# A change to a kernel

A Trainium2 kernel in Tile for eight cores. Each change is traced through the code before it is run; then its result is given, and at the end why.

## The inputs

From the reference program:

~~~python
kernel_name = 'mk_seq_postln_d2_jaxref_r8_4a9e5d'
~~~

The reference program's inputs, by name, type and shape, before any split over the cores:

~~~text
L0_attn_x: bfloat16 [2, 1024, 128]
L0_attn_Wq: bfloat16 [128, 128]
L0_attn_Wk: bfloat16 [128, 128]
L0_attn_Wv: bfloat16 [128, 128]
L0_ffn_router_w: bfloat16 [128, 8]
L0_ffn_w1: bfloat16 [8, 128, 512]
L0_ffn_b1: bfloat16 [8, 512]
L0_ffn_w2: bfloat16 [8, 512, 128]
L0_ffn_b2: bfloat16 [8, 128]
L1_attn_Wq: bfloat16 [128, 16, 64]
L1_attn_Wkv_down: bfloat16 [128, 32]
L1_attn_Wk_up: bfloat16 [32, 16, 64]
L1_attn_Wv_up: bfloat16 [32, 16, 64]
L1_attn_Wout: bfloat16 [16, 64, 128]
L1_ffn_gate_w: bfloat16 [8, 128]
L1_ffn_gate_b: bfloat16 [8]
L1_ffn_w1: bfloat16 [8, 512, 128]
L1_ffn_b1: bfloat16 [8, 512]
L1_ffn_w2: bfloat16 [8, 128, 512]
L1_ffn_b2: bfloat16 [8, 128]
~~~

## The kernel

This version passes the check below. Parts that the changes do not touch are left out, as marked.

~~~python
import numpy as np
import ml_dtypes
import concourse.bass as bass
from concourse import mybir
from concourse.masks import make_identity
BF = mybir.dt.bfloat16
HF = mybir.dt.float16
F32 = mybir.dt.float32
U32 = mybir.dt.uint32
ALU = mybir.AluOpType
ACTF = mybir.ActivationFunctionType
AX = mybir.AxisListType
GROUP = [list(range(8))]
P = 128
# ... lines 15 to 33 left out
def core_table():
    rows = []
    for c in range(8):
# ... lines 37 to 45 left out
        rows.append(np.concatenate([m1, w], axis=1))
    return np.concatenate(rows, axis=0).astype(ml_dtypes.bfloat16)
class Lazy:
    def __init__(self, tile, steps=(), cols=None):
        self.tile, self.steps, self.cols = tile, steps, cols
    def __getitem__(self, key):
        cols = None
        if self.cols is not None and not self.steps:
            ks = key if isinstance(key, tuple) else (key,)
            cols = 1
            for k, n in zip(list(ks)[1:] + [slice(None)] * (len(self.tile.shape) - len(ks)), self.tile.shape[1:]):
                cols *= len(range(*k.indices(n))) if isinstance(k, slice) else 1
        return Lazy(self.tile, self.steps + (("__getitem__", (key,), {}),), cols)
    def _step(self, name, args, kw):
        return Lazy(self.tile, self.steps + ((name, args, kw),), self.cols if name == "rearrange" else None)
    def rearrange(self, *args, **kw):
        return self._step("rearrange", args, kw)
    def get(self):
        v = self.tile.real
        for name, args, kw in self.steps:
# ... lines 66 to 73 stand in the diff
    def __init__(self, rec, name):
        self.rec, self.name = rec, name
    def __getattr__(self, method):
        return lambda *args, **kw: self.rec.add(self.name, method, args, kw)
class Op:
# ... lines 79 to 85 stand in the diff
        self.writer, self.readers = {}, {}
        for e in ("tensor", "scalar", "vector", "gpsimd", "sync"):
            setattr(self, e, Engine(self, e))
    @staticmethod
# ... lines 90 to 95 left out
    def size(a):
        if isinstance(a, Lazy):
            return a.cols or 0
        n = 1
        for d in a.shape[1:]:
            n *= d
        return n
    def cost(self, eng, method, outs, ins, kw):
        real = [a for a in outs + ins if not isinstance(a, Lazy)]
        n = max([self.size(a) for a in (ins if method in ("tensor_reduce", "bn_stats") else real)] or [0])
        if eng == "tensor":
            f32 = any(a.dtype == F32 for a in real)
            if method == "transpose":
                return 130.0 if f32 else 66.0
            n = self.size(ins[1])
            if f32:
                return 240.0
            if n < 64:
                return 26.0 if self.size(ins[0]) == P else 49.0
            return n * 0.514
        psum = any(isinstance(a, Lazy) for a in outs + ins)
        if eng == "scalar":
            extra = sum(93 for k in ("bias", "scale", "accum_out") if self.is_ap(kw.get(k)))
            return (51 if psum else 93) + 0.834 * n + extra
        if eng == "gpsimd":
            if method == "memset":
                return 28 + 0.84 * n
            return 123 + n * (0.83 if len(ins) < 2 else 5.0 if method == "tensor_scalar" else 1.85)
# ... lines 124 to 127 left out
        half = all(a.dtype in (BF, HF) for a in real if self.size(a) > 8)
        if method == "scalar_tensor_tensor":
            return 129 + 1.04 * n
        if method == "tensor_scalar":
            return (129 if len([a for a in ins if self.is_ap(a)]) > 1 else 70) + (0.26 if half and not psum else 1.04) * n
        if psum:
            f32 = any(a.tile.dt == F32 for a in outs + ins if isinstance(a, Lazy))
# ... lines 135 to 137 left out
    def add(self, eng, method, args, kw):
        outs = [kw[k] for k in ("out", "accum_out") if k in kw]
# ... lines 140 to 142 left out
        ins = [a for a in pos if self.is_ap(a)]
# ... lines 144 to 147 left out
        self.op(eng, fire, [self.key(a) for a in ins] + [a.tensor.name for a in self.also], [self.key(a) for a in outs], self.cost(eng, method, outs, ins, kw))
    def op(self, eng, fire, reads, writes, cost, lat=0.0):
        o = Op()
        o.n, o.eng, o.fire, o.cost, o.lat = len(self.ops), eng, fire, cost, lat
        o.deps, o.users, o.ready, o.start = {}, [], 0.0, None
        o.banks = {k for k in list(reads) + list(writes) if isinstance(k, Bank)}
        def after(p, raw):
            if p is not o:
                if p.eng != eng or p.lat:
                    d = p.lat + self.CROSS[p.eng]
                elif eng == "tensor" or not raw:
# ... lines 159 to 162 left out
        for k in reads:
            o.ready = max(o.ready, self.arrive.get(k, 0.0))
# ... lines 165 to 167 left out
            self.readers.setdefault(k, []).append(o)
        for k in writes:
# ... lines 170 to 172 left out
            for p in self.writer.get(k, []):
                after(p, False)
                if p.eng != eng:
                    same.append(p)
            self.writer[k] = [o]
            self.readers[k] = []
        for k in o.banks:
            k.left += 1
        self.ops.append(o)
    def schedule(self):
        ops = self.ops
        for o in ops:
            for p, d in o.deps.items():
                ops[p].users.append((o, d))
        for o in reversed(ops):
            o.prio = o.cost + max([u.prio + d for u, d in o.users] or [0.0])
            o.left = len(o.deps)
        free = {e: 0.0 for e in self.CROSS}
        slots = {t: [None] * n for t, n in self.SLOTS.items()}
        ready = {e: [o for o in ops if o.eng == e and not o.left] for e in free}
        order = []
        def slot_time(o):
            at, use = 0.0, {}
# ... lines 196 to 210 stand in the diff
            for e, queue in ready.items():
                for o in queue:
                    s = slot_time(o)
                    if s is None:
                        continue
                    at = max(free[e], o.ready, s[0])
                    k = (at, -o.prio)
# ... lines 218 to 225 stand in the diff
            if o.eng == "tensor" and at < 5000.0:
                o.cost *= 1.6
            free[o.eng] = at + o.cost
            for b in o.banks:
                b.left -= 1
                b.done = max(b.done, at + o.cost + self.CROSS[o.eng])
            for u, d in o.users:
                u.ready = max(u.ready, at + o.cost + d)
                u.left -= 1
                if not u.left:
                    ready[u.eng].append(u)
            order.append(o)
        return order
    def issue(self, order, pools, warm):
        busy, held = 0.0, {}
        for o in order:
            for b in o.banks:
                b.left += 1
        for o in order:
            gap = o.start - busy
            if o.eng == "tensor" and gap > 250:
                idle = [(b.done if b else 0.0, tag, i) for tag, n in self.SLOTS.items() for i in range(n)
                        for b in [held.get((tag, i))] if b is None or (b.left == 0 and b.done < busy + 60)]
                if idle:
                    _, tag, i = min(idle)
                    self.extra = getattr(self, "extra", 0) + 1
                    shape = [P, 2, 512] if tag == "S" else [P, 512]
                    ps = pools[tag].tile(shape, F32, name=f"warm_{self.extra}", tag=f"{tag}{i}")
# ... lines 254 to 261 stand in the diff
            o.fire()
class Direct:
    def __init__(self, nc):
        self.nc = nc
    def __getattr__(self, name):
        return getattr(self.nc, name)
    def op(self, eng, fire, *args):
        fire()
class Kernel:
# ... lines 271 to 295 stand in the diff
        self.nc.also = ()
    def _mm(self, out, lhsT, rhs, start, stop, skip):
        return self.nc.tensor.matmul(out, lhsT=lhsT, rhs=rhs, start=start, stop=stop, skip_group_check=skip)
    def warm(self, ps, n):
        for _ in range(n):
            self.real.tensor.matmul(ps, lhsT=self.zz[:, 0:P], rhs=self.zz[:, 0:P], start=True, stop=True)
    def copy(self, eng, out, in_):
        if eng == "a":
            self.nc.scalar.copy(out, in_)
        elif eng == "v":
# ... lines 306 to 308 left out
    def load(self):
        nc, ins, t = self.nc, self.ins, self.t
        nc = self.real
        def ld(out, in_, at=0.0):
            nc.sync.dma_start(out=out, in_=in_)
            self.nc.arrive[out.tensor.name] = max(self.nc.arrive.get(out.tensor.name, 0.0), 1000.0 * at)
        x = ins["L0_attn_x"]
        self.zz = t([P, 512], BF, "zz")
        nc.vector.memset(self.zz[:], 0.0)
        self.xk = [t([P, 4, P], BF, "xk") for _ in range(2)]
        xr = x[0].rearrange("(h p m) d -> h p m d", p=P, m=4)
        self.wqkv = [t([P, P], BF, "wqkv") for _ in range(3)]
        ld(out=self.xk[0][:], in_=xr[0], at=3.3)
        nc.scalar.dma_start(out=self.wqkv[0][:], in_=ins["L0_attn_Wq"][:, :])
        nc.scalar.dma_start(out=self.wqkv[1][:], in_=ins["L0_attn_Wk"][:, :])
        self.nc.arrive[self.wqkv[0].tensor.name], self.nc.arrive[self.wqkv[1].tensor.name] = 3000.0, 3700.0
        ld(out=self.xk[1][:], in_=xr[1], at=3.9)
# ... lines 326 to 331 left out
        ld(out=self.cc[:], in_=core[bass.ds(pid * P, P), :], at=4.4)
        self.m1, self.w3 = self.cc[:, 0:32], self.cc[:, 32:56]
        ld(out=self.wqkv[2][:], in_=ins["L0_attn_Wv"][:, :], at=4.9)
        self.b1p = [t([P, 512], BF, "b1p") for _ in range(2)]
        self.b2p = [t([P, P], BF, "b2p") for _ in range(2)]
# ... lines 337 to 340 left out
        ld(out=self.wq1[:], in_=ins["L1_attn_Wq"].rearrange("d h k -> d (h k)"), at=5.3)
        self.wkv1 = t([32, 2, P], BF, "wkv1")
        ld(out=self.wkv1[:, 0, :], in_=ins["L1_attn_Wk_up"].rearrange("c h k -> c (h k)"), at=5.9)
# ... lines 344 to 346 left out
        self.rw = t([P, 8], BF, "rw")
# ... lines 348 to 360 left out
        self.kvd = t([P, 32], BF, "kvd")
# ... lines 362 to 365 left out
        ld(out=self.w2s[:], in_=ins["L1_ffn_w2"][0], at=14.6)
        self.gw = t([8, P], BF, "gw")
        ld(out=self.gw[:], in_=ins["L1_ffn_gate_w"][:, :], at=14.7)
        self.gb = t([1, 8], BF, "gb")
        ld(out=self.gb[:], in_=ins["L1_ffn_gate_b"][:].unsqueeze(0), at=14.8)
        ld(out=self.b1p[1][0:8, :], in_=ins["L1_ffn_b1"][:, :], at=14.9)
        ld(out=self.b2p[1][0:8, :], in_=ins["L1_ffn_b2"][:, :], at=15.0)
    def consts(self):
        nc, t = self.nc, self.t
        self.real.scalar.preload_act_table_set("natural_log_exp_and_others")
# ... lines 376 to 378 left out
        self.ident = self.identb[:]
        self.identh = t([P, P], HF, "identh")
        make_identity(nc, self.identh[:])
        self.identf = t([P, P], F32, "identf")
        make_identity(nc, self.identf[:])
# ... lines 384 to 390 left out
        self.onesb = t([P, P], BF, "onesb")
        nc.vector.memset(self.onesb[:], 1.0)
# ... lines 393 to 396 left out
    def table(self):
# ... lines 398 to 403 left out
        for e in range(8):
            nc.vector.tensor_scalar(self.tbl[:, e, :], self.identh[:], float(e + 1), -1.0, op0=ALU.mult, op1=ALU.add)
    def consts2(self):
        nc, t = self.nc, self.t
        self.KT, self.V = [], []
        for tt in range(2):
            KT = [t([P, 4, P], HF, "KT") for _ in range(4)]
            for k in KT:
                nc.gpsimd.memset(k[:], 0.0)
            V = t([P, 4, 33], BF, "V")
# ... lines 414 to 425 stand in the diff
        nc.gpsimd.memset(self.owner[:], 1.0)
        for sign, base in ((1, 0), (-1, 63)):
            nc.gpsimd.affine_select(out=self.owner[:], in_=self.owner[:], pattern=[[sign, 512]], compare_op=ALU.is_ge, fill=0.0,
                                    base=base, channel_multiplier=-64 * sign)
        self.first = t([P, 8], HF, "first")
        nc.gpsimd.tensor_scalar(self.first[:], self.iota8[:], 0.5, None, op0=ALU.mult)
        self.rwf = t([P, 8], F32, "rwf")
        nc.gpsimd.tensor_copy(self.rwf[:], self.rw[:])
        self.upperh = t([P, P], HF, "upperh")
        nc.gpsimd.tensor_copy(self.upperh[:], self.upper)
        self.revh = t([P, P], HF, "revh")
# ... lines 437 to 443 stand in the diff
            o = 256 * h
            nc.tensor.transpose(pw[0:64, o:o + 128], self.wq1[:, k], self.ident)
            nc.tensor.transpose(pw[0:64, o + 128:o + 160], self.wkv1[:, 0, k], self.ident[0:32, 0:32])
# ... lines 447 to 458 stand in the diff
                self.mm(po[q:q + 32, 0:128], wt[:, h, 160:192], self.wo1[:, h, :])
        wvo = t([P, P], HF, "wvo")
        nc.scalar.copy(wvo[:], po[:, 0:128])
        yield
        self.wqk = t([P, 8, 64], HF, "wqkall")
        self.wvoall = t([P, 8, P], HF, "wvoall")
        self.allgather("aw", [(self.wqk, wqk[:]), (self.wvoall, wvo[:])])
# ... lines 466 to 470 left out
            r = slice(64 * s, 64 * s + 64)
            self.nc.gpsimd.tensor_copy(self.wv4[r], wvp[r, s])
    def ffn1_weights(self):
        nc, t = self.nc, self.t
# ... lines 475 to 500 stand in the diff
        yield
    def ffn1_send(self, after):
        self.allgather("w1", [(self.wall1, self.w1p[:])], [after])
        self.allgather("w2", [(self.wall2, self.w2p[:])], [after])
# ... lines 505 to 513 left out
    def allgather(self, stream, pairs, after=()):
        def fire():
            outs = [e[:] for e, _ in pairs]
            with self.tc.collective(replica_groups=GROUP, shared_outs=outs, sems=1, stream=stream) as cc:
                (recv,) = cc.sems
                for e, src in pairs:
                    cc.remote_dma_broadcast_einops(e[:], src, remote_sem=recv, repeat="R p f -> S p R f")
                cc.wait_inc(recv, 16 * len(pairs), acquire=outs)
        size = sum(8 * 2 * src.shape[0] * src.shape[1] for _, src in pairs)
        self.nc.op("gpsimd", fire, [src.tensor.name for _, src in pairs] + list(after), [e.tensor.name for e, _ in pairs], 300.0, 650.0 + size / 360.0)
    def ln_stats(self, z):
# ... lines 525 to 527 left out
        mv = t([P, 2], F32, "mv")
        nc.vector.bn_aggr(mv[:], st[:])
        return mv
    def ln_rstd(self, mv):
        nc = self.nc
        rs = self.t([P, 1], F32, "rs")
        nc.scalar.activation(rs[:], mv[:, 1:2], ACTF.Ln, bias=self.eps[:])
        nc.scalar.activation(rs[:], rs[:], ACTF.Exp, scale=-0.5)
        return rs
    def ln_apply(self, z, mv, rs, out):
        self.nc.vector.tensor_scalar(out, z[:], mv[:, 0:1], rs[:], op0=ALU.subtract, op1=ALU.mult)
    def g_lnroute(self, key, z, res):
        nc, t = self.nc, self.t
        wf, swn = self.router[key[0]]
        ps = self.psM()
        nc.tensor.transpose(ps[:, 0:P], z[:], self.identf[:])
# ... lines 544 to 548 left out
        mv = t([P, 2], F32, "mv")
        nc.vector.bn_aggr(mv[:], st[:])
        pl = self.psM()
        self.mm(pl[:, 0:8], zf[:], wf[:])
        yield
        rs = self.ln_rstd(mv)
        lg = t([P, 8], F32, "lg")
        nc.vector.scalar_tensor_tensor(lg[:], swn[:], mv[:, 0:1], pl[:, 0:8], op0=ALU.mult, op1=ALU.add)
        yield
        if key[0] == 1:
            nc.vector.scalar_tensor_tensor(lg[:], lg[:], rs[:], self.gbb[:], op0=ALU.mult, op1=ALU.add)
# ... lines 560 to 566 left out
        layer, tt = key
# ... lines 568 to 570 left out
        self.ln_apply(z, mv, rs, x16[:])
        x = t([P, P], F32, "x")
        nc.gpsimd.tensor_scalar(x[:], z[:], mv[:, 0:1], rs[:], op0=ALU.subtract, op1=ALU.mult)
        res.update(x=x, x16=x16, ix=ix)
        yield
        if layer == 0:
            nmx = t([P, 1], F32, "nmx")
            nc.vector.tensor_scalar(nmx[:], mx[:, 0:1], -1.0, rs[:], op0=ALU.mult, op1=ALU.mult)
            ex = t([P, 8], F32, "ex")
            es = t([P, 1], F32, "es")
            nc.scalar.activation(ex[:], lg[:], ACTF.Exp, bias=nmx[:], scale=rs[:], accum_out=es[:])
            nc.vector.reciprocal(self.gate[:, tt:tt + 1], es[:])
            yield
        pc = self.psM()
# ... lines 585 to 587 left out
        self.mm(pc[:, 0:8], self.ones[:], self.first[:], start=False, stop=True)
        own = t([P, 8], F32, "own")
        slot = t([P, 1], F32, "slot")
        nc.vector.scalar_tensor_tensor(own[:], pc[:, 0:8], 1.0, oh, op0=ALU.mult, op1=ALU.mult, accum_out=slot[:])
# ... lines 592 to 603 stand in the diff
        xd = [t([P, 256], HF, "xd") for _ in range(2)]
        for half in range(2):
            ps = self.psM()
            for k in (1, 0):
# ... lines 608 to 614 stand in the diff
        h = [t([P, 512], HF, "h") for _ in range(4)]
        for c in range(4):
            for e in range(8):
                self.mm(banks[c][:, 64 * e:64 * e + 64], self.w1c(layer, e, c), xd[e // 4][:, 64 * (e % 4):64 * (e % 4) + 64], start=False, stop=(e == 7), skip=True)
            if c % 2 == 0:
                nc.scalar.activation(h[c][:], banks[c], ACTF.Relu)
            else:
                nc.vector.tensor_scalar(h[c][:], banks[c], 0.0, None, op0=ALU.max)
        yield
        selT = [t([P, 4, P], HF, "selT") for _ in range(2)]
        for k in range(2):
            ps = self.psM(HF)
            for s in range(4):
                nc.tensor.transpose(ps[:, s * P:(s + 1) * P], sel[k][:, s * P:(s + 1) * P], self.identh[:])
            self.copy("va"[k], selT[k][:], ps[:, 0:512].rearrange("p (s n) -> p s n", s=4))
        Y = [t([P, 2, P], HF, "Y") for _ in range(2)]
        ps = [self.psM() for _ in range(2)]
# ... lines 632 to 641 left out
        for k in range(2):
            py = self.psM()
# ... lines 644 to 647 left out
    def masks(self, r):
# ... lines 649 to 651 left out
        r["dg"] = t([P, 8, P], HF, "dg", pool=self.wk)
        nc.vector.tensor_scalar(r["dg"][:], self.tbl[:], ixf[:], None, op0=ALU.is_equal)
        nc.vector.tensor_scalar(self.ohp[:, 0:8], self.iota8f[:], ixf[:], None, op0=ALU.is_equal)
    def g_ffn(self, key, r, bank, eng):
# ... lines 656 to 659 left out
        xm = [t([P, 4, P], HF, "xm", pool=self.wk) for _ in range(2)]
        for half in range(2):
            ps = bank()
            self.mm(ps, x16[:], dg[:, 4 * half:4 * half + 4, :].rearrange("p e n -> p (e n)"))
            self.copy(eng[half], xm[half][:], ps.rearrange("p (e n) -> p e n", e=4))
        po = self.psM(HF)
        nc.tensor.transpose(po[:, 0:P], self.ohp[:], self.identh[:])
        ohT = t([P, P], HF, "ohT")
        self.copy(eng[0], ohT[:], po[:, 0:P])
# ... lines 669 to 671 left out
        for k in range(2):
            p = bank()
# ... lines 674 to 678 left out
            hk = t([P, 2, P], HF, "hk", pool=self.wk)
            h.append(hk)
            src = p[:, 0:256].rearrange("p (c n) -> p c n", c=2)
            if eng[k] == "a":
                nc.scalar.activation(hk[:], src, ACTF.Relu)
# ... lines 684 to 686 left out
        Y = [t([P, 4, P], HF, "Yd", pool=self.wk) for _ in range(2)]
        ps = [bank(), bank()]
# ... lines 689 to 692 left out
        for half in range(2):
            for c in range(2):
                self.mm(ps[half], h[1][:, c, :], self.w2r(layer, half, 2 + c), start=False, stop=(c == 1))
            self.copy(eng[half], Y[half][:], ps[half].rearrange("p (e n) -> p e n", e=4))
        yield
        py = self.psM()
        self.mm(py[:, 0:P], ohT[:], self.b2p[layer][:], start=True, stop=False)
        for e in range(8):
            self.mm(py[:, 0:P], dg[:, e, :], Y[e // 4][:, e % 4, :], start=False, stop=(e == 7))
# ... lines 702 to 714 stand in the diff
        self.xT = [t([P, 4, P], BF, "xTk") for _ in range(2)]
# ... lines 716 to 731 stand in the diff
        xt(0)
        q(0)
        xt(1)
        pv = self.psM(BF)
        nc.tensor.transpose(pv[:, 0:P], self.wqkv[2][:], self.ident)
        self.wvT = t([P, P], BF, "wvT")
        nc.scalar.copy(self.wvT[:], pv[:, 0:P])
# ... lines 739 to 749 left out
    def scores0(self, tt):
        ps = self.psS()
        for h in range(tt + 1):
            last = h == tt
            if last:
                self.mm(ps[:, h, :], self.ident, self.pat[:, bass.ds(self.j3, 4), :].rearrange("p m k -> p (m k)"), start=True, stop=False)
            self.mm(ps[:, h, :], self.qT0[tt][:], self.xT[h][:].rearrange("d m p -> d (m p)"), start=not last, stop=True)
# ... lines 757 to 761 left out
    def exp0(self, tt, ps, nm):
        pr = self.t([P, 4 * tt + 4, P], HF, "pr")
        rsum = self.t([P, 1], F32, "rsum")
        self.nc.scalar.activation(pr[:].rearrange("p (h m) k -> p h (m k)", m=4), ps[:, 0:tt + 1, :], ACTF.Exp, bias=nm[:], accum_out=rsum[:])
        return pr, rsum
    def g_attn0(self, tt, out):
        nc, t = self.nc, self.t
# ... lines 769 to 775 stand in the diff
        for h in range(tt + 1):
            self.copy(("a", "va")[tt][h], pT[h][:], pts[h][:, 0:512].rearrange("p (m q) -> p m q", m=4))
        rinv = t([P, 1], F32, "rinv")
        nc.vector.reciprocal(rinv[:], rsum[:])
        yield
        py = self.psM()
# ... lines 782 to 784 left out
        nc.vector.scalar_tensor_tensor(z[:], py[:, 0:P], rinv[:], self.xk[tt][:, bass.ds(self.j, 1), :].rearrange("p o d -> p (o d)"), op0=ALU.mult, op1=ALU.add)
        yield
        yield from self.g_lnroute((0, tt), z, out)
    def pos_send(self):
        self.ev = self.t([P, 8, 16], HF, "ohall")
        self.allgather("pos", [(self.ev, self.oh[0][:].rearrange("p t e -> p (t e)"))])
    def g_positions(self):
        nc, t = self.nc, self.t
        E = []
        for k in range(3):
            w = t([P, 8, 16], HF, f"E{k}")
            nc.gpsimd.tensor_tensor(w[:], self.ev[:], self.w3[:, 8 * k:8 * k + 8].unsqueeze(2).to_broadcast([P, 8, 16]), op=ALU.mult)
            E.append(w)
        yield
        EA, EB, EC = E
        pp = self.psM()
# ... lines 801 to 804 left out
        self.mm(pp[:, 0:P], self.identh[:], flat(EB), start=False, stop=False, skip=True)
# ... lines 806 to 810 left out
        for tt in range(2):
            prod = t([P, 8, 8], F32, "prod")
            nc.vector.tensor_tensor(prod[:], o[:, :, tt, :], self.oh[0][:, tt, :].unsqueeze(1).to_broadcast([P, 8, 8]), op=ALU.mult)
            nc.vector.tensor_reduce(cnt[:, tt:tt + 1], prod[:], axis=AX.XY, op=ALU.add)
        self.sgate = t([P, 2], F32, "sgate")
        nc.vector.scalar_tensor_tensor(self.sgate[:], cnt[:], 255.5, self.gate[:], op0=ALU.is_lt, op1=ALU.mult)
        yield
    def g_finish0(self, tt, r):
        nc, t = self.nc, self.t
        z = t([P, P], F32, "z2")
        nc.vector.scalar_tensor_tensor(z[:], r["y"][:, 0:P], self.sgate[:, tt:tt + 1], r["x"][:], op0=ALU.mult, op1=ALU.add)
        mv = self.ln_stats(z)
# ... lines 823 to 828 stand in the diff
        nc.gpsimd.tensor_scalar(x2[:], z[:], mv[:, 0:1], rs[:], op0=ALU.subtract, op1=ALU.mult)
        r["x2"] = x2
        yield
        ps = self.psM(HF)
        nc.tensor.transpose(ps[:, 0:P], xh[:], self.identh[:])
# ... lines 834 to 848 stand in the diff
        nc.vector.tensor_copy(qT[:, :, ::-1, :], pq[:].rearrange("p (g c i) -> p g c i", g=4, c=4))
        r["qT"] = qT
        yield
        KT = self.KT[tt]
        own = every[:, bass.ds(self.b4, 4), :].rearrange("p r (m i) -> p m r i", m=4)
# ... lines 854 to 856 left out
    def values(self, tt):
        nc = self.nc
        pv = self.psM(HF)
# ... lines 860 to 866 stand in the diff
        q1 = qT[:, hp // 2].rearrange("p c i -> p (c i)")
# ... lines 868 to 893 stand in the diff
                self.mm(O[0:w, 33 * h:33 * h + 33], pt[:, q, col:col + w], V[:, m, :], start=(first and m == 0 and q == 0), stop=False, skip=True)
    def g_attn1(self, tt, r):
        nc, t = self.nc, self.t
# ... lines 897 to 899 left out
        for hp in range(8):
            if tt == 1:
                units.append((hp, 0, False, hp % 4 == 0))
            units.append((hp, tt, True, tt == 0 and hp % 4 == 0))
        n = len(units)
        late = []
        pt = self.scores1(units[0][0], units[0][1], qT, units[0][2])
        yield
        O = None
        for i, (hp, tk, diag, first) in enumerate(units):
            if i + 1 < n:
                u = units[i + 1]
                nxt = self.scores1(u[0], u[1], qT, u[2])
                if i == 0:
# ... lines 914 to 920 stand in the diff
                f()
            late = []
            if 2 * i + 2 == n or i + 1 == n:
                half = 0 if 2 * i + 2 == n else 1
                Ov = O[:, 0:264].rearrange("p (h c) -> p h c", c=33)
# ... lines 926 to 928 left out
                nc.vector.tensor_tensor(o[:], Ov[:, :, 0:32], rc.unsqueeze(2).to_broadcast([P, 8, 32]), op=ALU.mult)
                late.append(lambda o=o, half=half: self.turn1(o, pys, half))
            yield
# ... lines 932 to 938 stand in the diff
    def check1(self):
        nc, t = self.nc, self.t
        r = self.rall[:].rearrange("p t k h -> p (t k h)")
# ... lines 942 to 945 left out
        ps = self.psM()
# ... lines 947 to 952 left out
        every = t([32, 8, 48], HF, "okall")
        self.allgather("ok", [(every, row[:])])
        tot = t([1, 2], F32, "oktot")
        nc.vector.tensor_reduce(tot[:, 0:1], every[0:1, :, 0:32], axis=AX.XY, op=ALU.add)
        nc.vector.tensor_reduce(tot[:, 1:2], every[0:1, :, 32:48], axis=AX.XY, op=ALU.max)
        nc.vector.tensor_scalar(tot[:, 1:2], tot[:, 1:2], 64.5, None, op0=ALU.is_gt)
        self.bad = t([1, 1], mybir.dt.int32, "bad")
        nc.vector.scalar_tensor_tensor(self.bad[:], tot[:, 0:1], float(8 * 32 * P), tot[:, 1:2], op0=ALU.is_lt, op1=ALU.add)
    def safe1(self, tt, r):
# ... lines 962 to 964 left out
        for half in range(2):
            o = t([P, 8, 32], HF, "on")
            for h in range(8):
                hh = 8 * half + h
                S = self.psS()
                q1 = r["qT"][:, hh // 4].rearrange("p c i -> p (c i)")
                for k in range(tt + 1):
                    self.mm(S[:, k, :], q1, self.KT[k][hh % 4][:].rearrange("p m k -> p (m k)"), start=True, stop=(k < tt))
                for m in range(4):
                    self.mm(S[:, tt, m * P:(m + 1) * P], self.hide[:, m, :], self.identb[:], start=False, stop=(m == 3))
                nm = t([P, 1], F32, "nms", pool=self.wk)
                nc.vector.tensor_reduce(nm[:], S[:, 0:tt + 1, :], axis=AX.XY, op=ALU.max, negate=True)
                pr = t([P, nb, P], BF, f"prs{tt}", pool=self.wk)
# ... lines 978 to 984 stand in the diff
                    nc.vector.tensor_copy(pT[:], pt[:, 0:512].rearrange("p (m q) -> p m q", m=4))
                    for m in range(4):
                        self.mm(O[:, 0:33], pT[:, m, :], self.V[k][:, m, :], start=(k == 0 and m == 0), stop=(k == tt and m == 3))
                rc = t([P, 1], F32, "rcs", pool=self.wk)
                nc.vector.reciprocal(rc[:], O[:, 32:33])
                nc.vector.tensor_scalar(o[:, h, :], O[:, 0:32], rc[:], None, op0=ALU.mult)
            self.turn1(o, pys, half)
        r["late"], r["pys"] = [], pys
    def again(self, r):
        nc, t = self.nc, self.t
        self.hide = t([P, 4, P], BF, "hide")
        nc.vector.memset(self.hide[:], 0.0)
        for m in range(4):
            if m:
                nc.vector.memset(self.hide[:, m, P - 32 * m:P], NEG)
            nc.vector.tensor_scalar(self.hide[:, m, 96 - 32 * m:128 - 32 * m], self.m1, -1.0, -NEG, op0=ALU.add, op1=ALU.mult)
        self.table()
        def all_of(*gens):
            for g in gens:
                for _ in g:
                    pass
        for k in range(2):
            all_of(self.g_ffn((0, k), r[k], self.bankH, "av"), self.g_finish0(k, r[k]))
            self.values(k)
        for k in range(2):
            self.safe1(k, r[k])
            all_of(self.g_post1(k, r[k]), self.g_ffn((1, k), r[k], self.bankH, "av"), self.g_finish1(k, r[k]))
    def g_post1(self, tt, r):
# ... lines 1013 to 1016 left out
        py = self.psM()
# ... lines 1018 to 1020 left out
        nc.vector.tensor_tensor(z[:], py[:, 0:P], r["x2"][:], op=ALU.add)
        yield
        yield from self.g_lnroute((1, tt), z, r)
    def g_finish1(self, tt, r):
        nc, t = self.nc, self.t
        z = t([P, P], F32, "z4")
        nc.vector.tensor_tensor(z[:], r["y"][:, 0:P], r["x"][:], op=ALU.add)
        mv = self.ln_stats(z)
        yield
        rs = self.ln_rstd(mv)
        yield
        x4 = t([P, P], BF, "x4")
        self.ln_apply(z, mv, rs, x4[:])
        every = self.t([P, 8, P], BF, "outall")
        self.allgather(f"out{tt}", [(every, x4[:])])
        o = self.out.rearrange("b (t p r) d -> t p b (r d)", t=2, r=4)
        self.nc.op("sync", lambda: self.real.sync.dma_start(out=o[tt], in_=every[:].rearrange("p (b r) d -> p b (r d)", b=2)), [every.tensor.name], [f"out{tt}"], 2000.0)
        yield
    def run(self):
        t = self.t
        rec = self.nc = Recorder(self.real)
        self.load()
        self.consts()
        self.oh = [t([P, 2, 8], HF, "oh") for _ in range(2)]
        self.gate = t([P, 2], F32, "gate")
        self.rall = t([P, 2, 2, 8], F32, "rall")
        self.router = [None, None]
        self.consts2()
        self.attn0_prep()
        self.late_exp()
        self.v1()
        r = [{}, {}]
        def all_of(*gens):
# ... lines 1054 to 1064 stand in the diff
        all_of(self.ffn1_weights())
        self.ffn1_send(r[1]["lat"])
        for k in range(2):
            all_of(self.g_attn1(k, r[k]), self.g_post1(k, r[k]))
        all_of(self.g_slots(1, r))
        for k in range(2):
            all_of(self.g_finish1(k, r[k]))
        self.check1()
# ... lines 1073 to 1089 stand in the diff
~~~

## The check

Each version is built for the chip and then run in the instruction-level simulator with its race detector on. The run must end, and the outputs must be finite and agree with the reference within bounds. A version can fail by a data race, a semaphore race, a deadlock, NaN or inf, wrong values, a read of memory that it has not written, or a refusal by the build. The simulator fills memory that was never written with NaN and refuses most reads of bytes that still belong to an earlier tile. Tile gives a tile its slot at its first write; tiles of one tag take their slots in the order in which the code first writes them, while other ready work may be reordered; a deadlock over slots is found when the kernel is built.

## Change 1, to the kernel above

~~~diff
--- before.py
+++ after.py
@@ -66,8 +66,8 @@
             v = v[args[0]] if name == "__getitem__" else getattr(v, name)(*args, **kw)
         return v
 class Bank(Lazy):
-    def __init__(self, pool, tag, shape, dt, name):
-        self.pool, self.tag, self.shape, self.dt, self.name = pool, tag, shape, dt, name
+    def __init__(self, tag, shape, dt, name, strict):
+        self.tag, self.shape, self.dt, self.name, self.strict = tag, shape, dt, name, strict
         self.real, self.slot, self.left, self.done = None, None, 0, 0.0
         Lazy.__init__(self, self, (), 1)
 class Engine:
@@ -79,7 +79,7 @@
     __slots__ = ("eng", "fire", "cost", "lat", "deps", "users", "banks", "prio", "left", "ready", "start", "n")
 class Recorder:
     CROSS = {"tensor": 190.0, "scalar": 150.0, "vector": 150.0, "gpsimd": 150.0, "sync": 0.0}
-    SLOTS = {"S": 2, "h": 2, "m": 2}
+    SLOTS = {"S": 3, "m": 2}
     def __init__(self, nc):
         self.nc = nc
         self.ops, self.arrive = [], {}
@@ -196,15 +196,16 @@
             for b in o.banks:
                 if b.slot is None:
                     best = None
-                    for i, old in enumerate(slots[b.tag]):
-                        if (b.tag, i) in use.values():
-                            continue
-                        t = 0.0 if old is None else (old.done if old.left == 0 else None)
-                        if t is not None and (best is None or t < best[0]):
-                            best = (t, i)
+                    for tag in ("S",) if b.tag == "S" else ("m",) if b.strict else ("m", "S"):
+                        for i, old in enumerate(slots[tag]):
+                            if (tag, i) in use.values():
+                                continue
+                            t = 0.0 if old is None else (old.done if old.left == 0 else None)
+                            if t is not None and (best is None or t < best[0] - (250.0 if tag != best[1] else 0.0)):
+                                best = (t, tag, i)
                     if best is None:
                         return None
-                    at, use[b] = max(at, best[0]), (b.tag, best[1])
+                    at, use[b] = max(at, best[0]), best[1:]
             return at, use
         while len(order) < len(ops):
             pick = None
@@ -218,8 +219,20 @@
                     if pick is None or k < pick[0]:
                         pick = (k, o, s[1])
             (at, _), o, use = pick
+            best = 1.0
+            for p in ready[o.eng]:
+                if p is o or p.ready >= at + o.cost:
+                    continue
+                s = slot_time(p)
+                if s is None:
+                    continue
+                a = max(free[o.eng], p.ready, s[0])
+                gain = max(at + o.prio, at + o.cost + p.prio) - max(a + p.prio, a + p.cost + o.prio)
+                if gain > best:
+                    best, pick = gain, ((a, 0), p, s[1])
+            (at, _), o, use = pick
             for b, (tag, i) in use.items():
-                b.slot = i
+                b.slot = (tag, i)
                 slots[tag][i] = b
             ready[o.eng].remove(o)
             o.start = at
@@ -254,8 +267,12 @@
                     warm(ps[:, 0, 0:P] if tag == "S" else ps[:, 0:P], int(0.6 * gap / 66))
             for b in o.banks:
                 if b.real is None:
-                    b.real = b.pool.tile(b.shape, b.dt, name=b.name, tag=f"{b.tag}{b.slot}")
-                    held[b.tag, b.slot] = b
+                    tag, i = b.slot
+                    if tag == b.tag:
+                        b.real = pools[tag].tile(b.shape, b.dt, name=b.name, tag=f"{tag}{i}")
+                    else:
+                        b.real = pools[tag].tile([P, 2, b.shape[1]], b.dt, name=b.name, tag=f"{tag}{i}")[:, 0, :]
+                    held[b.slot] = b
                 b.left -= 1
             if o.eng == "tensor":
                 busy = o.start + o.cost
@@ -271,25 +288,30 @@
     def __init__(self, tc, ins, outs, pools):
         self.real = tc.nc
         self.tc, self.nc, self.ins, self.out = tc, tc.nc, ins, outs[0]
-        self.sb, self.wk, self.pS, self.pH, self.pM = pools
-        self.n = 0
+        self.sb, self.wk, pS, pM = pools
+        self.pools = {"S": pS, "m": pM}
+        self.n, self.rings = 0, {}
     def t(self, shape, dt=BF, name="t", pool=None):
         self.n += 1
         return (pool or self.sb).tile(shape, dt, name=f"{name}_{self.n}", tag=name if pool else f"{name}_{self.n}")
-    def bank(self, tag, cols, dt):
+    def bank(self, tag, cols, dt, strict=False):
         self.n += 1
         k = 1 if dt == F32 else 2
         shape = [P, 2, 512 * k] if tag == "S" else [P, cols * k]
-        pool = {"S": self.pS, "h": self.pH, "m": self.pM}[tag]
         if isinstance(self.nc, Direct):
-            return pool.tile(shape, dt, name=f"ps{tag}_{self.n}", tag=f"{tag}{self.n % 2}")
-        return Bank(pool, tag, shape, dt, f"ps{tag}_{self.n}")
+            return self.pools[tag].tile(shape, dt, name=f"ps{tag}_{self.n}", tag=f"{tag}{self.n % 2}")
+        return Bank(tag, shape, dt, f"ps{tag}_{self.n}", strict)
+    def ring(self, name, n, shape):
+        ts = self.rings.setdefault(name, [])
+        if len(ts) < n:
+            ts.append(self.t(shape, BF, name))
+            return ts[-1]
+        ts.append(ts.pop(0))
+        return ts[-1]
     def psS(self, dt=F32):
         return self.bank("S", 1024, dt)
-    def psH(self, dt=F32):
-        return self.bank("h", 512, dt)
-    def psM(self, dt=F32):
-        return self.bank("m", 512, dt)
+    def psM(self, dt=F32, strict=False):
+        return self.bank("m", 512, dt, strict)
     def mm(self, out, lhsT, rhs, start=True, stop=True, skip=False, after=()):
         self.nc.also = after
         self._mm(out, lhsT, rhs, start, stop, skip)
@@ -414,12 +436,6 @@
             nc.gpsimd.memset(V[:], 1.0)
             self.KT.append(KT)
             self.V.append(V)
-        self.pt = []
-        for k in range(4):
-            pt = t([P, 2, 512], BF, "PT")
-            nc.gpsimd.memset(pt[:, :, 288:416], 0.0)
-            self.pt.append(pt)
-        self.npt = 0
         self.slots = t([P, 512], HF, "slots")
         nc.gpsimd.iota(self.slots[:], pattern=[[1, 512]], base=0, channel_multiplier=0, allow_small_or_imprecise_dtypes=True)
         self.owner = t([P, 512], HF, "owner")
@@ -437,7 +453,7 @@
         nc.gpsimd.tensor_copy(self.revh[:], self.rev)
     def attn1_weights(self):
         nc, t = self.nc, self.t
-        pw = self.psS(BF)[:, 0, :]
+        pw = self.psM(BF)
         wt = t([64, 2, 192], HF, "wt")
         for h in range(2):
             k = slice(64 * h, 64 * h + 64)
@@ -447,12 +463,12 @@
             nc.tensor.transpose(pw[0:64, o + 160:o + 192], self.wkv1[:, 1, k], self.ident[0:32, 0:32])
         nc.scalar.copy(wt[:], pw[0:64, 0:512].rearrange("p (h f) -> p h f", h=2)[:, :, 0:192])
         yield
-        pk = self.psS()[:, 0, :]
+        pk = self.psM()
         for h in range(2):
             self.mm(pk[:, 32 * h:32 * h + 32], wt[:, h, 0:128], wt[:, h, 128:160])
         wqk = t([P, 64], HF, "wqk")
         nc.scalar.mul(wqk[:], pk[:, 0:64], 0.125)
-        po = self.psS()[:, 0, :]
+        po = self.psM()
         for d in range(2):
             for h in range(2):
                 q = 64 * d + 32 * h
@@ -475,26 +491,26 @@
         self.wall1 = t([P, 8, 512], BF, "wall1")
         self.wall2 = t([P, 8, 512], BF, "wall2")
         self.w1p = t([P, 512], BF, "w1p")
-        p1 = self.psH(BF)
+        p1 = self.psM(BF)
         for c in range(4):
             nc.tensor.transpose(p1[:, c * P:(c + 1) * P], self.w1s[:, c, :], self.ident)
         nc.vector.tensor_copy(self.w1p[:], p1[:, 0:512])
         yield
         self.w2p = t([P, 512], BF, "w2p")
-        p2 = self.psH(BF)
+        p2 = self.psM(BF)
         w2v = self.w2s[:].rearrange("d (p c) -> d c p", c=4)
         for c in range(4):
             nc.tensor.transpose(p2[:, c * P:(c + 1) * P], w2v[:, c, :], self.ident)
         nc.vector.tensor_copy(self.w2p[:], p2[:, 0:512])
         yield
-        pg = self.psH(BF)
+        pg = self.psM(BF)
         nc.tensor.transpose(pg[:, 0:8], self.gw[:], self.ident[0:8, 0:8])
         gwf = t([P, 8], F32, "gwf")
         nc.vector.tensor_copy(gwf[:], pg[:, 0:8])
         gwb = t([P, 8], BF, "gwb")
         nc.vector.tensor_copy(gwb[:], gwf[:])
-        self.router[1] = self.router_sums(gwb[:], gwf)
-        pb = self.psH()
+        self.router[1] = gwf, self.minus_sums(gwb[:], 8)
+        pb = self.psM()
         self.mm(pb[:, 0:8], self.onesb[0:1, :], self.gb[:])
         self.gbb = t([P, 8], F32, "gbb")
         nc.vector.tensor_copy(self.gbb[:], pb[:, 0:8])
@@ -592,12 +608,12 @@
         res["sel"] = t([P, 512], HF, "sel")
         nc.vector.tensor_scalar(res["sel"][:], self.slots[:], slot[:], None, op0=ALU.is_equal)
         yield
-    def router_sums(self, w, wf):
-        ps = self.psH()
-        self.mm(ps[:, 0:8], self.onesb[:], w)
-        swn = self.t([P, 8], F32, "swn")
-        self.nc.vector.tensor_scalar(swn[:], ps[:, 0:8], -1.0, None, op0=ALU.mult)
-        return wf, swn
+    def minus_sums(self, w, n):
+        ps = self.psM()
+        self.mm(ps[:, 0:n], self.onesb[:], w)
+        swn = self.t([P, n], F32, "swn")
+        self.nc.vector.tensor_scalar(swn[:], ps[:, 0:n], -1.0, None, op0=ALU.mult)
+        return swn
     def g_slots(self, layer, r):
         nc, t = self.nc, self.t
         sel = [q["sel"] for q in r]
@@ -608,7 +624,7 @@
                 self.mm(ps[:, 0:256], r[k]["x16"][:], sel[k][:, 256 * half:256 * half + 256], start=(k == 1), stop=(k == 0))
             self.copy("av"[half], xd[half][:], ps[:, 0:256])
         yield
-        banks = [self.bankH(), self.bankS(), self.bankH(), self.bankS()]
+        banks = [self.bankH() for _ in range(4)]
         b1 = self.b1p[layer][:].rearrange("e (p c) -> e c p", c=4)
         for c in range(4):
             self.mm(banks[c], b1[:, c, :], self.owner[:], start=True, stop=False, skip=True, after=[sel[1][:]])
@@ -702,13 +718,11 @@
         r["y"] = py
         yield
     def bankH(self):
-        return self.psH()[:]
-    def bankS(self):
-        return self.psS()[:, 0, :]
+        return self.psM()[:]
     def attn0_prep(self):
         nc, t = self.nc, self.t
         sc = 1.0 / np.sqrt(128.0)
-        pa = self.psH()
+        pa = self.psM()
         self.mm(pa[:, 0:P], self.wqkv[0][:], self.wqkv[1][:])
         self.A = t([P, P], HF, "A")
         nc.scalar.mul(self.A[:], pa[:, 0:P], sc)
@@ -716,16 +730,16 @@
         self.qT0 = [t([P, P], HF, "qT0") for _ in range(2)]
         self.v0 = [t([P, 4, P], HF, "v0") for _ in range(2)]
         def xt(h):
-            px = self.psS(BF)
+            px = self.psM(BF)
             for m in range(4):
-                nc.tensor.transpose(px[:, 0, m * P:(m + 1) * P], self.xk[h][:, m, :], self.ident)
-            nc.vector.tensor_copy(self.xT[h][:], px[:, 0, 0:512].rearrange("p (m q) -> p m q", m=4))
+                nc.tensor.transpose(px[:, m * P:(m + 1) * P], self.xk[h][:, m, :], self.ident)
+            nc.vector.tensor_copy(self.xT[h][:], px[:, 0:512].rearrange("p (m q) -> p m q", m=4))
         def q(h):
-            pq = self.psH()
+            pq = self.psM()
             self.mm(pq[:, 0:P], self.A[:], self.xT[h][:, bass.ds(self.j, 1), :].rearrange("d o i -> d (o i)"))
             nc.scalar.copy(self.qT0[h][:], pq[:, 0:P])
         def v(h):
-            pv = self.psH()
+            pv = self.psM()
             for m in range(4):
                 self.mm(pv[:, m * P:(m + 1) * P], self.xT[h][:, m, :], self.wvT[:])
             self.copy("av"[h], self.v0[h][:], pv[:].rearrange("p (m d) -> p m d", m=4))
@@ -769,7 +783,7 @@
         nb = 4 * (tt + 1)
         pr, rsum = self.e0[tt]
         pT = [t([P, 4, P], HF, "pT") for _ in range(tt + 1)]
-        pts = [self.psH(HF) for _ in range(tt + 1)]
+        pts = [self.psM(HF) for _ in range(tt + 1)]
         for m in range(nb):
             nc.tensor.transpose(pts[m // 4][:, (m % 4) * P:(m % 4 + 1) * P], pr[:, m, :], self.identh[:])
         yield
@@ -823,6 +837,24 @@
         yield
         rs = self.ln_rstd(mv)
         yield
+        ps = self.psM()
+        nc.tensor.transpose(ps[:, 0:P], z[:], self.identf[:])
+        zT = t([P, P], HF, "z2T")
+        nc.vector.tensor_copy(zT[:], ps[:, 0:P])
+        pz = self.psM()
+        self.mm(pz[:, 0:32], zT[:], self.kvd[:])
+        zl = t([P, 32], HF, "zl")
+        nc.vector.scalar_tensor_tensor(zl[:], self.kvs[:], mv[:, 0:1], pz[:, 0:32], op0=ALU.mult, op1=ALU.add)
+        D = t([P, P], HF, "rsd")
+        nc.vector.tensor_scalar(D[:], self.identh[:], rs[:], None, op0=ALU.mult)
+        pl = self.psM()
+        self.mm(pl[0:32, 0:P], zl[:], D[:])
+        lt = t([32, P], HF, "lat")
+        nc.vector.tensor_copy(lt[:], pl[0:32, 0:P])
+        every = t([32, 8, P], HF, "latall")
+        self.allgather(f"lat{tt}", [(every, lt[:])])
+        r["lat"] = every.tensor.name
+        yield
         xh = t([P, P], HF, "x2h")
         self.ln_apply(z, mv, rs, xh[:])
         x2 = t([P, P], F32, "x2")
@@ -834,15 +866,7 @@
         xT = t([P, P], HF, "xT")
         nc.vector.tensor_copy(xT[:], ps[:, 0:P])
         yield
-        pl = self.psM()
-        self.mm(pl[0:32, 0:P], self.kvd[:], xT[:])
-        lt = t([32, P], HF, "lat")
-        nc.vector.tensor_copy(lt[:], pl[0:32, 0:P])
-        every = t([32, 8, P], HF, "latall")
-        self.allgather(f"lat{tt}", [(every, lt[:])])
-        r["lat"] = every.tensor.name
-        yield
-        pq = self.psH()
+        pq = self.psM()
         for g in range(4):
             self.mm(pq[:, g * P:(g + 1) * P], self.wqk[:, 2 * g:2 * g + 2, :].rearrange("p r f -> p (r f)"), xT[:])
         qT = t([P, 4, 4, 32], HF, "qT1")
@@ -860,7 +884,7 @@
         for m in range(4):
             nc.tensor.transpose(pv[:, P * m:P * m + P], self.KT[tt][0][:, m, :], self.identh[:])
         nc.vector.tensor_copy(self.V[tt][:, :, 0:32], pv[:, 0:512].rearrange("p (m c) -> p m c", m=4)[:, :, 0:32])
-    SEG = (0, 128, 224, 320)
+    SEG = (0, 128, 224, 288)
     def scores1(self, hp, tk, qT, diag):
         nc = self.nc
         KT = self.KT[tk]
@@ -868,26 +892,24 @@
         S = self.psS()
         for m in range(4):
             w = P - 32 * m if diag else P
-            col = (self.SEG[m] if m < 3 else 288) if diag else P * m
+            col = self.SEG[m] if diag else P * m
             for q in range(2):
                 self.mm(S[:, q, col:col + w], KT[(2 * hp + q) % 4][:, m, :], q1[:, 0:w])
         if diag:
-            pt = self.pt[self.npt % 4]
-            self.npt += 1
-            nc.scalar.activation(pt[:, :, 0:288], S[:, :, 0:288], ACTF.Exp)
-            nc.scalar.activation(pt[:, :, 320:352], S[:, :, 288:320], ACTF.Exp)
+            pt = self.ring("PT", 8, [P, 2, 320])
+            nc.scalar.activation(pt[:], S[:, :, 0:320], ACTF.Exp)
             mk = self.m1.unsqueeze(1).unsqueeze(1).to_broadcast([P, 2, 2, 32])
             for v in (pt[:, :, 96:288].rearrange("p h (s w) -> p h s w", w=96)[:, :, :, 0:32],
-                      pt[:, :, 256:384].rearrange("p h (s w) -> p h s w", w=64)[:, :, :, 0:32]):
+                      pt[:, :, 256:320].rearrange("p h (s w) -> p h s w", w=32)):
                 nc.vector.tensor_tensor(v, v, mk, op=ALU.mult)
         else:
-            pt = self.t([P, 2, 512], BF, "PB", pool=self.wk)
+            pt = self.ring("PB", 4, [P, 2, 512])
             nc.scalar.activation(pt[:], S[:], ACTF.Exp)
         return pt
     def pv1(self, hp, tk, pt, O, diag, first):
         V = self.V[tk]
         for m in range(4):
-            w = (P, 96, 96, 96)[m] if diag else P
+            w = P - 32 * m if diag else P
             col = self.SEG[m] if diag else P * m
             for q in range(2):
                 h = (2 * hp + q) % 8
@@ -914,7 +936,7 @@
                     self.values(tt)
                 yield
             if first:
-                O = self.psM()
+                O = self.psM(strict=True)
             self.pv1(hp, tk, pt, O, diag, first)
             pt = nxt
             for f in late:
@@ -932,7 +954,7 @@
         r["late"], r["pys"] = late, pys
     def turn1(self, o, pys, half):
         nc = self.nc
-        po = self.psH(HF)
+        po = self.psM(HF)
         for s in range(2):
             nc.tensor.transpose(po[:, s * P:(s + 1) * P], o[:, 4 * s:4 * s + 4, :].rearrange("p h c -> p (h c)"), self.revh[:])
         nc.vector.tensor_copy(pys[:, half], po[:, 0:256].rearrange("p (s q) -> p s q", s=2))
@@ -978,7 +1000,7 @@
                 nc.scalar.activation(pr[:].rearrange("p (h m) k -> p h (m k)", m=4), S[:, 0:tt + 1, :], ACTF.Exp, bias=nm[:])
                 O = self.psM()
                 for k in range(tt + 1):
-                    pt = self.psH(BF)
+                    pt = self.psM(BF)
                     pT = t([P, 4, P], BF, "pTs", pool=self.wk)
                     for m in range(4):
                         nc.tensor.transpose(pt[:, m * P:(m + 1) * P], pr[:, 4 * k + m, :], self.ident)
@@ -1054,11 +1076,13 @@
             for g in gens:
                 for _ in g:
                     pass
-        self.router[0] = self.router_sums(self.rw[:], self.rwf)
+        self.router[0] = self.rwf, self.minus_sums(self.rw[:], 8)
         all_of(self.g_attn0(0, r[0]), self.g_attn0(1, r[1]), self.attn1_weights())
         self.attn1_weights2()
         self.pos_send()
         all_of(self.g_positions())
+        self.kvs = self.minus_sums(self.kvd[:], 32)
+        routed = [dict(q) for q in r]
         all_of(self.g_slots(0, r))
         for k in range(2):
             all_of(self.g_finish0(k, r[k]))
@@ -1073,17 +1097,16 @@
         order = rec.schedule()
         E = mybir.EngineType
         with self.tc.manual_schedule(engines={E.PE, E.Activation, E.DVE, E.Pool}):
-            rec.issue(order, {"S": self.pS, "h": self.pH, "m": self.pM}, self.warm)
+            rec.issue(order, self.pools, self.warm)
         self.nc = Direct(self.real)
         bad = self.real.values_load(self.bad[:], min_val=0, max_val=2)
         with self.tc.If(bad > 0):
-            self.again(r)
+            self.again(routed)
 def kernel(tc, ins, outs):
     with (
         tc.sbuf_pool(name="sbuf", bufs=1) as sb,
-        tc.sbuf_pool(name="work", bufs=4) as wk,
+        tc.sbuf_pool(name="work", bufs=2) as wk,
         tc.psum_pool(name="pS", bufs=1) as pS,
-        tc.psum_pool(name="pH", bufs=1) as pH,
         tc.psum_pool(name="pM", bufs=1) as pM,
     ):
-        Kernel(tc, ins, outs, (sb, wk, pS, pH, pM)).run()
+        Kernel(tc, ins, outs, (sb, wk, pS, pM)).run()
~~~

### Trace

1. Hunks in order.
 - `Bank`: drops the pool, gains `strict`.
 - `SLOTS`: `{"S": 3, "m": 2}`; the "h" pool is gone.
 - `slot_time`: an "m" bank may land in an "S" slot; slots become `(tag, i)`.
 - `schedule`: a look-ahead swap is added.
 - `issue`: builds the tile from the slot's tag and slices `[:, 0, :]` when the tags differ.
 - `Kernel`: two PSUM pools, a `ring` helper, no `psH`.
 - `consts2`: the four zero-padded PT tiles are removed.
 - `attn1_weights`, `ffn1_weights`, `attn0_prep`, `g_attn0`, `turn1`, `safe1`: banks become `psM`.
 - `router_sums` becomes `minus_sums(w, n)`.
 - `g_slots`: four `bankH` banks.
 - `g_finish0`: the latent is computed from raw z.
 - `SEG`, `scores1`, `pv1`: packed 320 columns, narrower widths.
 - `O` is strict. `run` adds `kvs` and `routed`; `again(routed)`. `wk` goes to 2 bufs.

2. PSUM space. An S tile of [P, 2, 512] F32 is 4 KiB, two banks; three take six banks. Two m tiles of 2 KiB take two. The total is 8 of 8. A BF or HF "m" bank has shape [P, 1024], so in an S slot it becomes [P, 2, 1024] at 2 bytes, again 4 KiB. `[:, 0, :]` is then exactly one 2 KiB bank. No m view crosses a bank.

3. Cross-slot views. `b.real` may now be an AP instead of a tile. `Lazy.get` applies `v[args[0]]` and `rearrange`, which an AP supports. Uses such as `pq[:].rearrange(...)` and `px[:, m * P:(m + 1) * P]` see [P, cols] either way. Shape and cost come from `b.shape`, which is unchanged.

4. Slot bookkeeping. `best` is `(t, tag, i)` and `best[1:]` is `(tag, i)`, the form tested by `use.values()` and unpacked by `for b, (tag, i) in use.items()`. `held[b.slot]` matches `held.get((tag, i))` in the warm search. A slot is reused only when `old.left == 0`, so all ops of the old bank already stand in `order`. `issue` follows `order`, so the new tile's first write comes after every access of the old one in program order. No slot cycle arises from swapping.

5. Does the look-ahead break dependences? `p` is taken from `ready[o.eng]`, whose members have `left == 0`, so `order` stays topological. `p is o` compares with the original pick, because `o` is rebound only after the loop. The second unpack receives `((a, 0), p, s[1])`, the right arity.

6. Can `pick` be None? Five slots serve m banks, three serve S banks, and two serve strict ones. `g_slots` holds four banks while `xd` needs one more `ps`; the fifth slot serves those in turn. In layer 1 the bias matmuls carry `after=[sel[1][:]]`, so they start only after the routing of tt = 1, which has 16 units against 8 for tt = 0. If tt = 0 still needed a strict `O` then, the four banks could fill m0 and m1 and stall the scheduler. That needs the shorter, earlier chain to finish last. The exact schedule cannot be formed here; a residual risk stays.

7. Packed diagonals. Widths 128, 96, 64, 32 at columns 0, 128, 224, 288 end at 128, 224, 288, 320. They fill 0:320 without gap, so `S[:, :, 0:320]` is fully written before `Exp`. The last 32 columns of the segments start at 96, 192, 256, 288. The first view, `96:288` with w=96, gives 96 and 192; the second, `256:320` with w=32, gives 256 and 288. Both views are [P, 2, 2, 32], matching `mk`.

8. Were the removed zeros needed? The old code read 96 columns for m = 2 and 3, hence the padding. Now `w = P - 32 * m` reads 64 and 32, ending at 288 and 320. For the unit with `first`, m=0 q=0 writes `O[0:128]` with start and clears all four quadrants. Other heads use other columns; their m=0 write, 128 wide, overwrites where bits are clear. Later m add on quadrants 0–2, 0–1 and 0. By the Trainium skill's PSUM page, bits act per quadrant and column; all widths are multiples of 32, so no partial quadrant exists.

9. Rings. `ring("PT", 8, ...)` makes tiles on calls 1 to 8; call 9 pops the oldest. tt = 0 makes 8 diagonal units and tt = 1 makes 8 more, so each PT tile is reused once. PB has 8 uses over 4 tiles. Each use starts with an `Exp` over the whole tile, so nothing unwritten is read. The recorder keeps `self.readers` and `self.writer` by key; the line adding the read-before-write edge is left out, but Tile itself orders same-tile accesses in issue order. What issue order rests on is that unseen recorder edge, the one other reused SBUF tiles take too.

10. SBUF. PT goes from 4 × 2048 = 8192 to 8 × 1280 = 10240 bytes; PB stays 8192; the other `wk` tags halve. No growth of note.

11. Latent algebra. `pz` = zT.T @ kvd is [128, 32]. `kvs` = minus the column sums on every partition, so `zl` = (z − mean)·W. The instruction has one PSUM input, `pz`, which is legal. `D` is diag(rs), and `pl[0:32]` = zl.T @ D is [32, 128], scaled per token: the old kvd.T @ xT. Only fp16 rounding of z and zl differs. `kvs` is recorded before `g_finish0`, and `kvd` is filled in `load`. `r["lat"]` is still set before `ffn1_send`.

12. The direct path has m0 and m1 by parity of `self.n`. In `safe1` let O be n=a; pt is a+1, pT a+2, and for k=1 pt is a+3. Neither pt shares O's tag. `ps = [bank(), bank()]` in `g_ffn` has consecutive numbers. The new `g_finish0` banks are each read before the next is written.

13. `wk` with 2 bufs: `xm`, printed `hk` and `Yd` make two live tiles each; `pTs`, `prs`, `nms` and `rcs` are used one after another. Two slots hold them.

14. `routed` copies the dicts after layer-0 routing, with `x`, `x16`, `ix`, `sel`, all from `t`. `again` sets `qT`, `y`, `x2`, `pys` anew. No stale PSUM handle enters the branch.

15. Weighing. The riskiest new access is the 320-column read and the narrower `pv1`; `SEG = (0, 128, 224, 288)` with `w = P - 32 * m` closes it. The m banks in S slots close through `[:, 0, :]` and `old.left == 0`. What remains is a scheduler stall that needs an unlikely order. The forecast is a pass.

Verdict before the run: it passes the check (chance of passing: 84 in 100).

### Result

The version passed the check.

## Why change 1 passed

A near version deadlocked:

~~~text
concourse.bass_interp.DeadlockException: Deadlock detected!
Tile PT_264_412 (needed by I-1040, InstActivation from kernel.py::147) is waiting for a slot of tag 'PT' of pool 'work' (bufs=4); all of that tag's slots are held by PT_221_387, PT_223_388, PT_227_389, PT_231_391.
Tile psS_267_1055 (needed by I-1056, InstMatmult from kernel.py::147) is waiting for a slot of tag 'S1' of pool 'pS' (bufs=1); all of that tag's slots are held by psS_263_1026.
If the tiles on a line above must be live at the same time, raise bufs= for their tag or give some of them another tag.
[cut]
~~~

From that version to this one:

~~~diff
--- before.py
+++ after.py
@@ -291,5 +291,5 @@
         self.sb, self.wk, pS, pM = pools
         self.pools = {"S": pS, "m": pM}
-        self.n = 0
+        self.n, self.rings = 0, {}
     def t(self, shape, dt=BF, name="t", pool=None):
         self.n += 1
@@ -302,4 +302,11 @@
             return self.pools[tag].tile(shape, dt, name=f"ps{tag}_{self.n}", tag=f"{tag}{self.n % 2}")
         return Bank(tag, shape, dt, f"ps{tag}_{self.n}", strict)
+    def ring(self, name, n, shape):
+        ts = self.rings.setdefault(name, [])
+        if len(ts) < n:
+            ts.append(self.t(shape, BF, name))
+            return ts[-1]
+        ts.append(ts.pop(0))
+        return ts[-1]
     def psS(self, dt=F32):
         return self.bank("S", 1024, dt)
@@ -890,5 +897,5 @@
                 self.mm(S[:, q, col:col + w], KT[(2 * hp + q) % 4][:, m, :], q1[:, 0:w])
         if diag:
-            pt = self.t([P, 2, 320], BF, "PT", pool=self.wk)
+            pt = self.ring("PT", 8, [P, 2, 320])
             nc.scalar.activation(pt[:], S[:, :, 0:320], ACTF.Exp)
             mk = self.m1.unsqueeze(1).unsqueeze(1).to_broadcast([P, 2, 2, 32])
@@ -897,5 +904,5 @@
                 nc.vector.tensor_tensor(v, v, mk, op=ALU.mult)
         else:
-            pt = self.t([P, 2, 512], BF, "PB", pool=self.wk)
+            pt = self.ring("PB", 4, [P, 2, 512])
             nc.scalar.activation(pt[:], S[:], ACTF.Exp)
         return pt
@@ -1076,4 +1083,5 @@
         all_of(self.g_positions())
         self.kvs = self.minus_sums(self.kvd[:], 32)
+        routed = [dict(q) for q in r]
         all_of(self.g_slots(0, r))
         for k in range(2):
@@ -1094,9 +1102,9 @@
         bad = self.real.values_load(self.bad[:], min_val=0, max_val=2)
         with self.tc.If(bad > 0):
-            self.again(r)
+            self.again(routed)
 def kernel(tc, ins, outs):
     with (
         tc.sbuf_pool(name="sbuf", bufs=1) as sb,
-        tc.sbuf_pool(name="work", bufs=4) as wk,
+        tc.sbuf_pool(name="work", bufs=2) as wk,
         tc.psum_pool(name="pS", bufs=1) as pS,
         tc.psum_pool(name="pM", bufs=1) as pM,
~~~

The weak place is the storage of the exponentials. `schedule` models only the slots in `SLOTS = {"S": 3, "m": 2}`, and `issue` then fixes that order for Tile.

In the near version each diagonal unit took `self.t([P, 2, 320], BF, "PT", pool=self.wk)`, a fresh name per unit. The recorder therefore saw no link between a fifth `Exp` and the `pv1` matmuls still reading the first four, and could place it ahead of them. Tile had only bufs=4: the message shows PT_264_412 waiting while PT_221_387, PT_223_388, PT_227_389 and PT_231_391 hold every slot. It also shows a matmul, I-1056, waiting for S1, held by psS_263_1026. Likely I-1040 is the `Exp` that would empty that bank, and the matmuls that would free a PT slot stand behind I-1056 on the tensor queue.

Here `pt = self.ring("PT", 8, [P, 2, 320])` with `ts.append(ts.pop(0))` returns the same tile on the ninth call. Reuse carries the same name, which goes into `reads` and `writes`. The recorder can then put the old readers before the new `Exp` (the edge's own lines are left out). No pool slot is awaited. `PB` gets the same treatment. The rule comes from the code and the message.

`routed` serves the fallback: layer 1's `res.update(x=x, x16=x16, ix=ix)` overwrites layer 0's entries.

On a chip. No chip run of this version is shown, and a pass in the simulator leaves that open.

The trace in hindsight. The forecast was right. Step 9 decided it: 16 diagonal uses over 8 tiles and 8 `PB` uses over 4 both recount, and it names the recorder edge as what reuse rests on. It did not say that fresh `wk` tiles lie outside `SLOTS`, which is the risk the ring removes.

One sentence is false: step 11 says that only the fp16 rounding of z and zl differs, but `D` is an HF tile, so rs is rounded to fp16 as well, where the old path used the F32 `rs` in `ln_apply` and rounded only the product. The check's bounds held with it. The sums in steps 2, 7, 10 and 12 recount.

Step 9 rested on a left-out line, and step 6 on a schedule that it could not form. The pass settles both for this build: the order found deadlocks nowhere, which answers step 6, and the outputs agree with the reference, which answers step 9. Step 14 is true but omits why the copy matters. Whether the run took the `again(routed)` arm is not shown, so its values there count as not run.

To carry over. Where a kernel's own scheduler fixes the issue order before Tile assigns slots, check that each rotating tile's reuse is visible to that scheduler, as a modelled slot or a repeated name; a pool tag with limited bufs that it does not model can deadlock.
